# A change to a kernel

A Trainium2 kernel in Tile for eight cores. Each change is traced through the code before it is run; then its result is given, and at the end why.

## The inputs

From the reference program:

~~~python
kernel_name = 'mk_seq_postln_d1_jaxref_r4_95e708'
~~~

The reference program's inputs, by name, type and shape, before any split over the cores:

~~~text
L0_attn_x: bfloat16 [8, 512, 256]
L0_attn_Wq: bfloat16 [256, 256]
L0_attn_bq: bfloat16 [256]
L0_attn_Wk: bfloat16 [256, 256]
L0_attn_bk: bfloat16 [256]
L0_attn_Wv: bfloat16 [256, 256]
L0_attn_bv: bfloat16 [256]
L0_attn_Wo: bfloat16 [256, 256]
L0_attn_bo: bfloat16 [256]
L0_attn_head_mask: bfloat16 [16]
L0_ffn_wq: bfloat16 [256, 256]
L0_ffn_wk: bfloat16 [256, 256]
L0_ffn_wv: bfloat16 [256, 256]
L0_ffn_wo: bfloat16 [256, 256]
L0_ffn_w_router: bfloat16 [256, 8]
L0_ffn_wg: bfloat16 [8, 256, 704]
L0_ffn_wu: bfloat16 [8, 256, 704]
L0_ffn_wd: bfloat16 [8, 704, 256]
L0_ffn_g1: bfloat16 [256]
L0_ffn_g2: bfloat16 [256]
~~~

## The kernel

This version passes the check below.

~~~python
import numpy as np
import concourse.bass as bass
import concourse.tile as tile
from concourse import mybir
dt = mybir.dt
AF = mybir.ActivationFunctionType
ALU = mybir.AluOpType
AX = mybir.AxisListType
BF, F16, F32, U32 = dt.bfloat16, dt.float16, dt.float32, dt.uint32
PSUM = bass.MemoryType.PSUM
S, D, H, HD, E, HID = 512, 256, 16, 16, 8, 704
NT = S // 128
HC = [(i * 128, min(128, HID - i * 128)) for i in range(6)]
def input_shard_spec():
    return {"L0_attn_x": (("core_a", "core_b", "hbm"), None, None)}
def _tables():
    inv = 1.0 / 10000.0 ** (np.arange(0, HD, 2, dtype=np.float32) / HD)
    f = np.einsum("i,j->ij", np.arange(S, dtype=np.float32), inv).astype(np.float32)
    cos, sin = np.cos(f), np.sin(f)
    t = np.concatenate([cos, cos, -sin, sin], axis=1).astype(np.float32)
    return t.reshape(NT, 128, 32).transpose(1, 0, 2).copy()
def kernel(tc, ins, outs):
    nc = tc.nc
    g = {k[3:]: v for k, v in ins.items()}
    out = outs[0]
    from contextlib import ExitStack
    with ExitStack() as es, ExitStack() as blk:
        cp = es.enter_context(tc.tile_pool(name="const", bufs=1))
        wk = es.enter_context(tc.tile_pool(name="work", bufs=2))
        ps_s = es.enter_context(tc.tile_pool(name="ps_s", bufs=4, space=PSUM))
        ps_o = es.enter_context(tc.tile_pool(name="ps_o", bufs=1, space=PSUM))
        ps_m = es.enter_context(tc.tile_pool(name="ps_m", bufs=2, space=PSUM))
        ps_d = es.enter_context(tc.tile_pool(name="ps_d", bufs=1, space=PSUM))
        hp = es.enter_context(tc.tile_pool(name="hid", bufs=2))
        es1 = ExitStack()
        ap_ = es1.enter_context(tc.tile_pool(name="attn", bufs=1))
        pp = es1.enter_context(tc.tile_pool(name="ptile", bufs=3))
        blk.enter_context(tc.block(schedule_with_timeline_sim=True))
        x_l = g["attn_x"][0]
        xT = ap_.tile([128, 2, S], BF, name="xT")
        nc.sync.dma_start_transpose(xT[:], x_l)
        wT = ap_.tile([128, 2, 1024], BF, name="wT")
        for i, n in enumerate(["attn_Wk", "attn_Wq", "attn_Wv", "attn_Wo"]):
            o = {0: 256, 1: 0, 2: 512, 3: 768}[i]
            nc.sync.dma_start_transpose(wT[:, :, o:o + 256], g[n][:, :])
        x_n = ap_.tile([128, NT, D], BF, name="x_n")
        brow = cp.tile([1, 1024], BF, name="brow")
        for i, n in enumerate(["attn_bq", "attn_bk", "attn_bv", "attn_bo"]):
            nc.scalar.dma_start(out=brow[:, i * 256:(i + 1) * 256], in_=g[n].rearrange("(o d) -> o d", o=1))
        ones1 = cp.tile([1, 128], BF, name="ones1")
        nc.vector.memset(ones1[:], 1.0)
        import ml_dtypes
        tabd = nc.inline_tensor(_tables(), name="rope_tab")
        mkd = nc.inline_tensor(np.where(np.triu(np.ones((128, 128), bool), 1), -1e30, 0.0).astype(ml_dtypes.bfloat16), name="mask_d")
        iod = nc.inline_tensor(np.tile(np.arange(8, dtype=np.float32), (128, 1)), name="iota_d")
        wz = wk.tile([128, 512], BF, name="wz", bufs=1)
        nc.vector.memset(wz[:], 0.0)
        warm = ps_d.tile([128, 512], F32, name="dp")
        for _ in range(13):
            nc.tensor.matmul(warm[:], wz[:, 0:128], wz[:], start=True, stop=True)
        w2 = cp.tile([128, 2, 1024], BF, name="w2")
        gb = cp.tile([128, 2, D], BF, name="gb")
        hmask = cp.tile([128, H], BF, name="hmask")
        wr = cp.tile([128, 2, E], BF, name="wr")
        tab = cp.tile([128, NT, 32], F32, name="tab")
        cmask = cp.tile([128, 128], BF, name="cmask")
        iota8 = cp.tile([128, 8], F32, name="iota8")
        first_loads = nc.vector.tensor_scalar(wT[:, :, 0:256], wT[:, :, 0:256], 0.25, None, ALU.mult).ins
        late = ExitStack()
        late.enter_context(tc.issue_after(first_loads))
        nc.gpsimd.dma_start(out=x_n[:], in_=x_l.rearrange("(t p) d -> p t d", p=128))
        for i, n in enumerate(["ffn_wq", "ffn_wk", "ffn_wv", "ffn_wo"]):
            nc.gpsimd.dma_start(out=w2[:, :, i * 256:(i + 1) * 256], in_=g[n].rearrange("(c p) d -> p c d", p=128))
        for i, n in enumerate(["ffn_g1", "ffn_g2"]):
            nc.gpsimd.dma_start(out=gb[:, i, :], in_=g[n].rearrange("(o d) -> o d", o=1).broadcast_to([128, D]))
        nc.gpsimd.dma_start(out=hmask[:], in_=g["attn_head_mask"].rearrange("(o d) -> o d", o=1).broadcast_to([128, H]))
        nc.gpsimd.dma_start(out=wr[:], in_=g["ffn_w_router"].rearrange("(c p) e -> p c e", p=128))
        nc.gpsimd.dma_start(out=tab[:], in_=tabd[:, :, :])
        nc.gpsimd.dma_start(out=cmask[:], in_=mkd[:, :])
        nc.gpsimd.dma_start(out=iota8[:], in_=iod[:, :])
        late.close()
        idd = nc.inline_tensor(np.eye(128).astype(ml_dtypes.bfloat16), name="ident_d")
        ident = cp.tile([128, 128], BF, name="ident")
        nc.scalar.dma_start(out=ident[:], in_=idd[:, :])
        iomd = nc.inline_tensor(np.tile(np.arange(256, dtype=np.float32) - 256.0, (128, 1)).astype(ml_dtypes.bfloat16), name="iotam_d")
        iotam = cp.tile([128, 256], BF, name="iotam")
        with tc.issue_after(first_loads):
            nc.gpsimd.dma_start(out=iotam[:], in_=iomd[:, :])
        trid = nc.inline_tensor(np.triu(np.ones((128, 128)), 1).astype(ml_dtypes.bfloat16), name="tri_d")
        tri = cp.tile([128, 128], BF, name="tri")
        with tc.issue_after(first_loads):
            nc.gpsimd.dma_start(out=tri[:], in_=trid[:, :])
        ones = cp.tile([128, 128], BF, name="ones")
        nc.gpsimd.memset(ones[:], 1.0)
        c_eps = cp.tile([128, 2], F32, name="c_eps")
        nc.vector.memset(c_eps[:], -0.5)
        NE0 = E
        def moe_tiles(pool, es):
            return {e: (pool.tile([128, 2, 768], BF, name=f"wg{e}"), pool.tile([128, 2, 768], BF, name=f"wu{e}"),
                        pool.tile([128, 6, D], BF, name=f"wd{e}")) for e in es}
        mw = moe_tiles(cp, range(NE0))
        def load_expert(e):
            a, b, c = mw[e]
            for w in (a, b):
                nc.gpsimd.memset(w[:, :, HID:768], 0.0)
            nc.scalar.dma_start(out=a[:, :, 0:HID], in_=g["ffn_wg"][e].rearrange("(c p) h -> p c h", p=128))
            yield
            nc.scalar.dma_start(out=b[:, :, 0:HID], in_=g["ffn_wu"][e].rearrange("(c p) h -> p c h", p=128))
            yield
            nc.scalar.dma_start(out=c[:, 0:5, :], in_=g["ffn_wd"][e, 0:640, :].rearrange("(c p) d -> p c d", p=128))
            nc.scalar.dma_start(out=c[0:64, 5, :], in_=g["ffn_wd"][e, 640:704, :])
            yield
        nc.vector.tensor_scalar(brow[:, 0:256], brow[:, 0:256], 0.25, None, ALU.mult)
        nc.gpsimd.tensor_scalar(w2[:, :, 0:256], w2[:, :, 0:256], 0.25, None, ALU.mult)
        aug = [ap_.tile([128, 2, H, 64], BF, name=f"aug{t}") for t in range(3)]
        for t in range(3):
            nc.vector.memset(aug[t][:, :, :, 48:64], 0.0)
        qkT = [[ap_.tile([128, 16, 128], BF, name=f"qkT{l}{t}") for t in range(NT)] for l in range(2)]
        va = [[ap_.tile([128, H, 34], BF, name=f"va{l}{t}") for t in range(NT)] for l in range(2)]
        for l in range(2):
            for t in range(NT):
                nc.vector.memset(va[l][t][:, :, 32:34], 1.0)
        x1 = [cp.tile([128, D], F32, name=f"x1_{t}") for t in range(NT)]
        hres = [cp.tile([128, D], F32, name=f"h_{t}") for t in range(NT)]
        hnb = [cp.tile([128, D], BF, name=f"hnb{t}") for t in range(NT)]
        sel = [cp.tile([128, E], BF, name=f"sel{t}") for t in range(NT)]
        pm = [cp.tile([128, E], F32, name=f"pm{t}") for t in range(NT)]
        cnt = cp.tile([128, 2], F32, name="cnt")
        comb = [cp.tile([128, E], F32, name=f"comb{t}") for t in range(NT)]
        def rpow(dst, src, eps, n=1):
            t_ = wk.tile([128, n], F32, name="rp")
            nc.gpsimd.tensor_scalar(t_[:], src, eps, None, ALU.add)
            nc.gpsimd.tensor_tensor(dst, t_[:], c_eps[:, 0:n], ALU.pow)
        def make_aug(l, t, qk, pv):
            a = aug[(0, 2, 1, 0, 1, 2, 0, 1)[l * NT + t]]
            hi = a[:, :, :, 0:16]
            qk4 = qk.rearrange("p (a h) d -> p a h d", a=2)
            nc.scalar.copy(hi, qk4)
            eng = nc.gpsimd if l else nc.vector
            eng.tensor_tensor(a[:, 0, :, 16:32], qk4[:, 0], a[:, 0, :, 0:16], ALU.subtract)
            eng.tensor_tensor(a[:, 1, :, 32:48], qk4[:, 1], a[:, 1, :, 0:16], ALU.subtract)
            nc.gpsimd.tensor_copy(a[:, 0, :, 32:48], a[:, 0, :, 0:16])
            nc.gpsimd.tensor_copy(a[:, 1, :, 16:32], a[:, 1, :, 0:16])
            if l == 0 and t % 2 == 1:
                for w in range(2):
                    av = a[:, w].rearrange("p (b h) d -> p b (h d)", h=2)
                    tp = ps_m.tile([128, 8, 128], BF, name="mm")
                    for b in range(8):
                        nc.tensor.transpose(tp[:, b, :], av[:, b, :], ident[:])
                    (nc.vector.tensor_copy if w else nc.scalar.copy)(qkT[l][t][:, w * 8:w * 8 + 8, :], tp[:])
            else:
                nc.sync.dma_start_transpose(qkT[l][t][:], a[:].rearrange("p w h d -> p (w h d)"))
            v = va[l][t]
            nc.scalar.copy(v[:, :, 0:16], pv)
            nc.vector.tensor_tensor(v[:, :, 16:32], pv, v[:, :, 0:16], ALU.subtract)
        def qkv1(t):
            qk = ps_s.tile([128, 512], F32, name="sp")
            pv = ps_d.tile([128, 512], F32, name="dp")
            ts_ = slice(t * 128, (t + 1) * 128)
            for c in range(2):
                nc.tensor.matmul(qk[:], xT[:, c, ts_], wT[:, c, 0:512], start=(c == 0), stop=False)
            nc.tensor.matmul(qk[:], ones1[:], brow[:, 0:512], start=False, stop=True)
            for c in range(2):
                nc.tensor.matmul(pv[:, 0:256], xT[:, c, ts_], wT[:, c, 512:768], start=(c == 0), stop=False)
            nc.tensor.matmul(pv[:, 0:256], ones1[:], brow[:, 512:768], start=False, stop=True)
            make_aug(0, t, qk[:].rearrange("p (h d) -> p h d", d=16), pv[:, 0:256].rearrange("p (h d) -> p h d", d=16))
        def split_T(src, name, eng=nc.gpsimd, hi=None):
            hl = wk.tile([128, 2, D], BF, name="hl")
            hi = hl[:, 0] if hi is None else hi
            eng.tensor_copy(hi, src)
            eng.tensor_tensor(hl[:, 1], src, hi, ALU.subtract)
            parts = (hi, hl[:, 1])
            tp = ps_m.tile([128, 4, 128], BF, name="mm")
            for i in range(4):
                nc.tensor.transpose(tp[:, i, :], parts[i // 2][:, (i % 2) * 128:(i % 2) * 128 + 128], ident[:])
            dst = wk.tile([128, 4, 128], BF, name=name)
            nc.scalar.copy(dst[:], tp[:])
            return dst
        def shape(l, qb):
            return (NT, 4, 1) if l == 0 else (qb + 1, (16, 8, 4, 4)[qb], (4, 2, 1, 1)[qb])
        def front(l, qb, u, st):
            nk, nh, hb = shape(l, qb)
            w = nk * 128
            P = pp.tile([128, nh, w], F16, name="P", tag="P")
            for pr in range(nh // (2 * hb)):
                sp = [ps_s.tile([128, 512], F32, name="sp") for _ in range(2)]
                if l == 1:
                    for a in range(2):
                        dst = sp[a][:, 0:hb * w].rearrange("p (h k) -> p h k", h=hb)[:, :, qb * 128:w]
                        nc.tensor.matmul(dst, ident[:], cmask[:].unsqueeze(1).broadcast_to([128, hb, 128]), start=True, stop=False, skip_group_check=True)
                for hi_ in range(hb):
                    b = (u * nh) // 2 + pr * hb + hi_
                    for kb in range(nk):
                        for a in range(2):
                            r = slice(64 * a, 64 * a + 64)
                            nc.tensor.matmul(sp[a][:, hi_ * w + kb * 128:hi_ * w + (kb + 1) * 128], qkT[l][qb][r, b, :], qkT[l][kb][r, 8 + b, :],
                                             start=(l == 0 and kb == 0), stop=(kb == nk - 1), skip_group_check=True)
                for a in range(2):
                    nm = wk.tile([128, 4], F32, name="nm", bufs=8)
                    nc.vector.tensor_reduce(nm[:, 0:hb], sp[a][:, 0:hb * w].rearrange("p (h k) -> p h k", h=hb), AX.X, ALU.max, negate=True)
                    for hi_ in range(hb):
                        st["exp"] = nc.scalar.activation(P[:, (pr * hb + hi_) * 2 + a, :], sp[a][:, hi_ * w:(hi_ + 1) * w], AF.Exp, bias=nm[:, hi_:hi_ + 1], scale=1.0)
                yield
            PT = pp.tile([128, nh * nk, 128], F16, name="PT", tag="PT")
            nc.sync.dma_start_transpose(PT[:], P[:].rearrange("p a k -> p (a k)"))
            st["PT", u] = PT
        def back(l, qb, u, st):
            nk, nh, hb = shape(l, qb)
            PT = st["PT", u]
            for hh in range(nh):
                h = u * nh + hh
                if h == 0:
                    st["O"] = wk.tile([128, H, 16], F32, name="O")
                if h % 8 == 0:
                    st["o_ps"] = ps_o.tile([128, 8, 34], F32, name="o_ps")
                O, o_ps = st["O"], st["o_ps"]
                for kb in range(nk):
                    nc.tensor.matmul(o_ps[:, h % 8, :], PT[:, hh * nk + kb, :], va[l][kb][:, h, :],
                                     start=(h % 8 == 0 and kb == 0), stop=(kb == nk - 1), skip_group_check=True)
                if h % 8 < 7:
                    continue
                oh = h // 8
                rc = wk.tile([128, 8], F32, name="rc")
                nc.vector.reciprocal(rc[:], o_ps[:, :, 32])
                if l == 0:
                    nc.gpsimd.tensor_tensor(rc[:], rc[:], hmask[:, oh * 8:oh * 8 + 8], ALU.mult)
                os_ = wk.tile([128, 8, 16], F32, name="os")
                nc.vector.tensor_reduce(os_[:], o_ps[:, :, 0:32].rearrange("p h (two d) -> p h d two", two=2), AX.X, ALU.add)
                nc.gpsimd.tensor_tensor(O[:, oh * 8:oh * 8 + 8, :], os_[:], rc[:].unsqueeze(2).broadcast_to([128, 8, 16]), ALU.mult)
        def proj(OT, w, o, bias, res=None):
            y = ps_m.tile([128, 512], F32, name="mm")
            for i in range(4):
                nc.tensor.matmul(y[:, 0:256], OT[:, i, :], w[:, i % 2, o:o + 256], start=(i == 0), stop=(i == 3 and bias is None))
            if bias is not None:
                nc.tensor.matmul(y[:, 0:256], ones1[:], bias, start=False, stop=False)
                nc.tensor.matmul(y[:, 0:256], ident[:], res, start=False, stop=True)
            return y
        def mid(t, O):
            OT = split_T(O[:].rearrange("p h d -> p (h d)"), "OT")
            yield
            yield
            y = proj(OT, wT, 768, brow[:, 768:1024], x_n[:, t, :])
            r = y[:, 0:256]
            st = wk.tile([128, 6], F32, name="st")
            mv = wk.tile([128, 2], F32, name="mv")
            nc.vector.bn_stats(st[:], r)
            nc.vector.bn_aggr(mv[:], st[:])
            yield
            rs = wk.tile([128, 4], F32, name="rs")
            rpow(rs[:, 0:1], mv[:, 1:2], 1e-5)
            yield
            nc.vector.tensor_scalar(x1[t][:], r, mv[:, 0:1], rs[:, 0:1], ALU.subtract, ALU.mult)
            nc.gpsimd.tensor_scalar(rs[:, 1:2], rs[:, 0:1], rs[:, 0:1], mv[:, 1:2], ALU.mult, ALU.mult)
            rpow(rs[:, 2:3], rs[:, 1:2], 1e-6)
            rn = wk.tile([128, D], F32, name="rn")
            yield
            nc.vector.scalar_tensor_tensor(rn[:], x1[t][:], rs[:, 2:3], gb[:, 0, :], ALU.mult, ALU.mult)
            rT = split_T(rn[:], "rT")
            yield
            yield
            qk = ps_m.tile([128, 512], F32, name="mm")
            pv = ps_m.tile([128, 512], F32, name="mm")
            for i in range(4):
                nc.tensor.matmul(qk[:], rT[:, i, :], w2[:, i % 2, 0:512], start=(i == 0), stop=(i == 3))
            for i in range(4):
                nc.tensor.matmul(pv[:, 0:256], rT[:, i, :], w2[:, i % 2, 512:768], start=(i == 0), stop=(i == 3))
            yield
            qk4 = qk[:].rearrange("p (h two d) -> p h two d", two=2, d=8)
            t1 = wk.tile([128, 32, 2, 8], F32, name="t1", bufs=1)
            t2 = wk.tile([128, 32, 2, 8], F32, name="t2", bufs=1)
            tabt = tab[:, t, :].rearrange("p (k two d) -> p k two d", k=2, two=2)
            nc.vector.tensor_tensor(t1[:], qk4, tabt[:, 0].unsqueeze(1).broadcast_to([128, 32, 2, 8]), ALU.mult)
            for j in range(2):
                nc.vector.tensor_tensor(t2[:, :, j, :], qk4[:, :, 1 - j, :], tabt[:, 1, j].unsqueeze(1).broadcast_to([128, 32, 8]), ALU.mult)
            nc.gpsimd.tensor_tensor(t1[:], t1[:], t2[:], ALU.add)
            yield
            make_aug(1, t, t1[:].rearrange("p h two d -> p h (two d)"), pv[:, 0:256].rearrange("p (h d) -> p h d", d=16))
        def post(t, O):
            OT = split_T(O[:].rearrange("p h d -> p (h d)"), "OT", nc.vector if t == 3 else nc.gpsimd)
            yield
            yield
            y = proj(OT, w2, 768, None)
            h = hres[t]
            nc.vector.tensor_tensor(h[:], y[:, 0:256], x1[t][:], ALU.add)
            st = wk.tile([128, 6], F32, name="st")
            mv = wk.tile([128, 2], F32, name="mv")
            nc.vector.bn_stats(st[:], h[:])
            nc.vector.bn_aggr(mv[:], st[:])
            yield
            rs = wk.tile([128, 4], F32, name="rs")
            nc.vector.scalar_tensor_tensor(rs[:, 1:2], mv[:, 0:1], mv[:, 0:1], mv[:, 1:2], ALU.mult, ALU.add)
            rpow(rs[:, 2:3], rs[:, 1:2], 1e-6)
            hn = wk.tile([128, D], F32, name="rn")
            yield
            nc.vector.scalar_tensor_tensor(hn[:], h[:], rs[:, 2:3], gb[:, 1, :], ALU.mult, ALU.mult)
            hT = split_T(hn[:], "rT", nc.vector if t == 3 else nc.gpsimd, hnb[t][:])
            yield
            yield
            lp = ps_m.tile([128, 512], F32, name="mm")
            for i in range(4):
                nc.tensor.matmul(lp[:, 0:E], hT[:, i, :], wr[:, i % 2, :], start=(i == 0), stop=(i == 3))
            lg = wk.tile([128, E], F32, name="lg")
            nc.vector.tensor_copy(lg[:], lp[:, 0:E])
            yield
            mx = wk.tile([128, 8], F32, name="mx")
            ix = wk.tile([128, 8], U32, name="ix")
            nc.vector.max_with_indices(mx[:], ix[:], lg[:])
            ixf = wk.tile([128, 2], F32, name="ixf")
            nc.vector.tensor_copy(ixf[:], ix[:, 0:2])
            yield
            m1 = wk.tile([128, E], F32, name="m1")
            nc.vector.tensor_scalar(m1[:], iota8[:], ixf[:, 0:1], None, ALU.is_equal)
            nc.vector.scalar_tensor_tensor(sel[t][:], iota8[:], ixf[:, 1:2], m1[:], ALU.is_equal, ALU.add)
            yield
            po = ps_m.tile([128, 512], F32, name="mm")
            odd = t % 2 == 1
            nc.tensor.matmul(po[:, 0:E], tri[:], sel[t][:], start=True, stop=not odd)
            if odd:
                nc.tensor.matmul(po[:, 0:E], ones[:], sel[t - 1][:], start=False, stop=True)
                for i in range(2):
                    nc.tensor.matmul(po[:, E:2 * E], ones[:], sel[t - 1 + i][:], start=(i == 0), stop=(i == 1))
            nc.vector.scalar_tensor_tensor(pm[t][:], sel[t][:], -256.0, po[:, 0:E], ALU.mult, ALU.add)
            if odd:
                nc.vector.tensor_reduce(cnt[:, t // 2:t // 2 + 1], po[:, E:2 * E], AX.X, ALU.max)
            yield
            df = wk.tile([128, 4], F32, name="df")
            nc.vector.tensor_tensor(df[:, 0:1], mx[:, 0:1], mx[:, 1:2], ALU.subtract)
            nc.scalar.activation(df[:, 1:2], df[:, 0:1], AF.Tanh, scale=0.5)
            yield
            sc = 0.25 if t < 2 else 0.5
            nc.vector.tensor_scalar(df[:, 2:3], df[:, 1:2], sc, sc, ALU.mult, ALU.add)
            nc.vector.tensor_scalar(df[:, 3:4], df[:, 1:2], -sc, sc, ALU.mult, ALU.add)
            yield
            c1 = wk.tile([128, E], F32, name="c1")
            nc.vector.tensor_scalar(c1[:], iota8[:], ixf[:, 0:1], df[:, 2:3], ALU.is_equal, ALU.mult)
            nc.vector.tensor_scalar(comb[t][:], iota8[:], ixf[:, 1:2], df[:, 3:4], ALU.is_equal, ALU.mult)
            nc.vector.tensor_tensor(comb[t][:], comb[t][:], c1[:], ALU.add)
            nc.gpsimd.tensor_tensor(hres[t][:], hres[t][:], x1[t][:], ALU.add)
        def moe_steps(base):
            live, accs = {}, {}
            def gather(n):
                gr, e = divmod(n, E)
                gw = hp.tile([128, 2, 2, 128], BF, name="gw")
                io = iotam[:, base:base + 128]
                for i in range(2):
                    t = 2 * gr + i
                    nc.vector.tensor_scalar(gw[:, i, 0, :], io, pm[t][:, e:e + 1], None, ALU.is_equal)
                    nc.gpsimd.tensor_scalar(gw[:, i, 1, :], io, pm[t][:, e:e + 1], comb[t][:, e:e + 1], ALU.is_equal, ALU.mult)
                xp = ps_m.tile([128, 512], F32, name="mm")
                for c in range(2):
                    for i in range(2):
                        nc.tensor.matmul(xp[:, c * 128:(c + 1) * 128], hnb[2 * gr + i][:, c * 128:(c + 1) * 128], gw[:, i, 0, :], start=(i == 0), stop=(i == 1), skip_group_check=True)
                for i in range(2):
                    nc.tensor.matmul(xp[:, 256 + i * 128:384 + i * 128], gw[:, i, 1, :], ident[:], start=True, stop=True, skip_group_check=True)
                xw = hp.tile([128, 4, 128], BF, name="xw", bufs=4)
                nc.scalar.copy(xw[:].rearrange("p a f -> p (a f)"), xp[:])
                live[n] = [xw]
            def gate_up(n):
                gr, e = divmod(n, E)
                wg, wu, wd = mw[e]
                xw = live[n][0]
                hT = hp.tile([128, 6, 128], BF, name="hT")
                def cols(dst, o, wt, c):
                    for k in range(2):
                        nc.tensor.matmul(dst[:, o:o + 128], wt[:, k, c * 128:(c + 1) * 128], xw[:, k, :], start=(k == 0), stop=(k == 1), skip_group_check=True)
                for part in range(2):
                    gp = ps_s.tile([128, 512], F32, name="sp")
                    if part == 0:
                        up = ps_s.tile([128, 512], F32, name="sp")
                        for c in range(4):
                            cols(gp, c * 128, wg, c)
                        for c in range(4):
                            cols(up, c * 128, wu, c)
                        n_ = 512
                        g_, u_ = gp[:], up[:]
                        h_ = hT[:, 0:4, :].rearrange("p c f -> p (c f)")
                    else:
                        for c in range(2):
                            cols(gp, c * 128, wg, 4 + c)
                        for c in range(2):
                            cols(gp, 256 + c * 128, wu, 4 + c)
                        n_ = 256
                        g_, u_ = gp[:, 0:256], gp[:, 256:512]
                        h_ = hT[:, 4:6, :].rearrange("p c f -> p (c f)")
                    sl = wk.tile([128, 512], F32, name="sl")
                    if gr == 0:
                        nc.scalar.activation(sl[:, 0:n_], g_, AF.Tanh, scale=0.5)
                        nc.vector.scalar_tensor_tensor(sl[:, 0:n_], sl[:, 0:n_], 1.0, g_, ALU.add, ALU.mult)
                    else:
                        nc.scalar.activation(sl[:, 0:n_], g_, AF.Silu)
                    nc.vector.tensor_tensor(h_, u_, sl[:, 0:n_], ALU.mult)
                live[n].append(hT)
            def down(n):
                gr, e = divmod(n, E)
                wd, hT = mw[e][2], live[n][1]
                dp = ps_m.tile([128, 512], F32, name="mm")
                for c, (o, n_) in enumerate(HC):
                    nc.tensor.matmul(dp[:, 0:256], hT[0:n_, c, :], wd[0:n_, c, :], start=(c == 0), stop=(c == 5))
                eo = hp.tile([128, D], BF, name="eo")
                (nc.vector.tensor_copy if gr else nc.scalar.copy)(eo[:], dp[:, 0:256])
                live[n].append(eo)
            def scatter(n):
                gr, e = divmod(n, E)
                xw, _, eo = live.pop(n)
                if e == 0:
                    accs[gr] = ps_d.tile([128, 512], F32, name="dp")
                accp = accs[gr]
                for i in range(2):
                    nc.tensor.matmul(accp[:, i * 256:(i + 1) * 256], xw[:, 2 + i, :], eo[:], start=(e == 0 and i == 0), stop=(e == E - 1), skip_group_check=True)
                if e == E - 1:
                    for i in range(2):
                        h = hres[2 * gr + i]
                        nc.vector.tensor_tensor(h[:], accp[:, i * 256:(i + 1) * 256], h[:], ALU.add)
            N = 2 * E
            for i in range(-2, N + 1):
                if i + 2 < N:
                    gather(i + 2)
                if 0 <= i + 1 < N:
                    gate_up(i + 1)
                if 0 <= i < N:
                    down(i)
                if 0 <= i - 1:
                    scatter(i - 1)
                yield i
        for t in (0, 2, 1, 3):
            qkv1(t)
        import itertools
        loads = itertools.chain(*[load_expert(e) for e in range(NE0)])
        units = [(l, qb, u) for l, qb in ((0, 0), (0, 1), (0, 2), (0, 3), (1, 0), (1, 1), (1, 2), (1, 3)) for u in range(16 // shape(l, qb)[1])]
        state = {(l, qb): {} for l in range(2) for qb in range(NT)}
        chains, pend, done = [], [], set()
        def tick():
            for c in list(chains):
                if c[0][0] == 1 and any(d[0][0] == 0 for d in chains):
                    continue
                try:
                    with tc.high_priority():
                        next(c[1])
                except StopIteration:
                    chains.remove(c)
                    done.add(c[0])
        def n_mid():
            return any(c[0][0] == 0 for c in chains)
        def finish_back():
            l, qb, u = pend.pop(0)
            back(l, qb, u, state[l, qb])
            if u == 16 // shape(l, qb)[1] - 1:
                O = state[l, qb]["O"]
                chains.append(((l, qb), (post if l else mid)(qb, O)))
        for n, (l, qb, u) in enumerate(units):
            if l == 1:
                while any((0, t) not in done for t in range(qb + 1)):
                    if not any(c[0][0] == 0 for c in chains):
                        finish_back()
                    tick()
            for _ in front(l, qb, u, state[l, qb]):
                tick()
            if n >= 2:
                if n >= 5:
                    with tc.issue_after(state[l, qb]["exp"].ins):
                        next(loads, None)
            pend.append((l, qb, u))
            if len(pend) > 2:
                finish_back()
            tick()
            if l == 1 and n_mid():
                for _ in range(1):
                    tick()
        steps = moe_steps(0)
        at = [-3]
        def moe_tick(last):
            if (1, 1) in done and at[0] < last:
                at[0] = next(steps)
        while pend:
            finish_back()
            tick()
            moe_tick(E - 3)
        for _ in loads:
            pass
        while chains:
            tick()
            moe_tick(E - 3)
        for _ in steps:
            pass
        flag = cp.tile([128, 1], dt.int32, name="flag")
        nc.vector.tensor_tensor(flag[:], cnt[:, 0:1], cnt[:, 1:2], ALU.max)
        rv = nc.values_load(flag[0:1, 0:1], min_val=0, max_val=256)
        blk.close()
        with tc.If(rv > 128):
            for _ in moe_steps(128):
                pass
        blk.enter_context(tc.block(schedule_with_timeline_sim=True))
        es1.close()
        mp = es.enter_context(tc.tile_pool(name="moe", bufs=1))
        mine = [mp.tile([128, D], BF, name=f"mine{t}") for t in range(NT)]
        for t in range(NT):
            r = hres[t]
            st = wk.tile([128, 6], F32, name="st")
            mv = wk.tile([128, 2], F32, name="mv")
            nc.vector.bn_stats(st[:], r[:])
            nc.vector.bn_aggr(mv[:], st[:])
            rs = wk.tile([128, 4], F32, name="rs")
            rpow(rs[:, 0:1], mv[:, 1:2], 1e-5)
            nc.vector.tensor_scalar(mine[t][:], r[:], mv[:, 0:1], rs[:, 0:1], ALU.subtract, ALU.mult)
        every = [mp.tile([128, 8, D], BF, name=f"every{t}") for t in range(NT)]
        with tc.collective(replica_groups=[list(range(8))], shared_outs=[e_[:] for e_ in every], sems=NT) as cc:
            for t in range(NT):
                cc.remote_dma_broadcast_einops(every[t][:], mine[t][:], remote_sem=cc.sems[t], repeat="R p f -> S p R f")
            for t in range(NT):
                cc.wait_inc(cc.sems[t], 16, acquire=[every[t][:]])
        for t in range(NT):
            eng = nc.sync if t % 2 == 0 else nc.scalar
            eng.dma_start(out=out[:, t * 128:(t + 1) * 128, :].rearrange("r p d -> p r d"), in_=every[t][:])
~~~

## The check

Each version is built for the chip and then run in the instruction-level simulator with its race detector on. The run must end, and the outputs must be finite and agree with the reference within bounds. A version can fail by a data race, a semaphore race, a deadlock, NaN or inf, wrong values, a read of memory that it has not written, or a refusal by the build. The simulator fills memory that was never written with NaN and refuses most reads of bytes that still belong to an earlier tile. Tile gives a tile its slot at its first write; tiles of one tag take their slots in the order in which the code first writes them, while other ready work may be reordered; a deadlock over slots is found when the kernel is built. The race detector takes semaphore waits and drains, with what follows from them, as order. Queue order serves between TensorE's matmuls and transposes, except in the row-tile case below; on another engine it does not order a compute instruction's write after an earlier compute instruction's read, whatever the distance. It also counts as data races, when nothing orders them, two engines on one PSUM bank and 32-partition quadrant, reads included; two matmuls from different row tiles of one tiling mode into one bank and quadrant; and two Pool instructions in which different Q7 cores both read or both write the same 16 partitions, the cores being counted from each operand's start partition. A wait on an engine's compute instruction covers its earlier compute instructions. Most reads of SBUF or PSUM bytes last written under another tensor's name are refused, padding included.

## Change 1, to the kernel above

~~~diff
--- before.py
+++ after.py
@@ -103,6 +103,7 @@
             a, b, c = mw[e]
             for w in (a, b):
                 nc.gpsimd.memset(w[:, :, HID:768], 0.0)
+            nc.gpsimd.memset(c[64:128, 5, :], 0.0)
             nc.scalar.dma_start(out=a[:, :, 0:HID], in_=g["ffn_wg"][e].rearrange("(c p) h -> p c h", p=128))
             yield
             nc.scalar.dma_start(out=b[:, :, 0:HID], in_=g["ffn_wu"][e].rearrange("(c p) h -> p c h", p=128))
@@ -336,11 +337,11 @@
             nc.vector.tensor_scalar(comb[t][:], iota8[:], ixf[:, 1:2], df[:, 3:4], ALU.is_equal, ALU.mult)
             nc.vector.tensor_tensor(comb[t][:], comb[t][:], c1[:], ALU.add)
             nc.gpsimd.tensor_tensor(hres[t][:], hres[t][:], x1[t][:], ALU.add)
-        def moe_steps(base):
+        def make_moe(base, pools):
             live, accs = {}, {}
             def gather(n):
                 gr, e = divmod(n, E)
-                gw = hp.tile([128, 2, 2, 128], BF, name="gw")
+                gw = pools[0].tile([128, 2, 2, 128], BF, name="gw")
                 io = iotam[:, base:base + 128]
                 for i in range(2):
                     t = 2 * gr + i
@@ -352,14 +353,14 @@
                         nc.tensor.matmul(xp[:, c * 128:(c + 1) * 128], hnb[2 * gr + i][:, c * 128:(c + 1) * 128], gw[:, i, 0, :], start=(i == 0), stop=(i == 1), skip_group_check=True)
                 for i in range(2):
                     nc.tensor.matmul(xp[:, 256 + i * 128:384 + i * 128], gw[:, i, 1, :], ident[:], start=True, stop=True, skip_group_check=True)
-                xw = hp.tile([128, 4, 128], BF, name="xw", bufs=4)
+                xw = pools[0].tile([128, 4, 128], BF, name="xw", bufs=4)
                 nc.scalar.copy(xw[:].rearrange("p a f -> p (a f)"), xp[:])
                 live[n] = [xw]
             def gate_up(n):
                 gr, e = divmod(n, E)
                 wg, wu, wd = mw[e]
                 xw = live[n][0]
-                hT = hp.tile([128, 6, 128], BF, name="hT")
+                hT = pools[0].tile([128, 6, 128], BF, name="hT")
                 def cols(dst, o, wt, c):
                     for k in range(2):
                         nc.tensor.matmul(dst[:, o:o + 128], wt[:, k, c * 128:(c + 1) * 128], xw[:, k, :], start=(k == 0), stop=(k == 1), skip_group_check=True)
@@ -394,9 +395,9 @@
                 gr, e = divmod(n, E)
                 wd, hT = mw[e][2], live[n][1]
                 dp = ps_m.tile([128, 512], F32, name="mm")
-                for c, (o, n_) in enumerate(HC):
-                    nc.tensor.matmul(dp[:, 0:256], hT[0:n_, c, :], wd[0:n_, c, :], start=(c == 0), stop=(c == 5))
-                eo = hp.tile([128, D], BF, name="eo")
+                for c in range(6):
+                    nc.tensor.matmul(dp[:, 0:256], hT[:, c, :], wd[:, c, :], start=(c == 0), stop=(c == 5))
+                eo = pools[0].tile([128, D], BF, name="eo")
                 (nc.vector.tensor_copy if gr else nc.scalar.copy)(eo[:], dp[:, 0:256])
                 live[n].append(eo)
             def scatter(n):
@@ -411,6 +412,9 @@
                     for i in range(2):
                         h = hres[2 * gr + i]
                         nc.vector.tensor_tensor(h[:], accp[:, i * 256:(i + 1) * 256], h[:], ALU.add)
+            return gather, gate_up, down, scatter
+        def moe_steps(fns):
+            gather, gate_up, down, scatter = fns
             N = 2 * E
             for i in range(-2, N + 1):
                 if i + 2 < N:
@@ -466,7 +470,8 @@
             if l == 1 and n_mid():
                 for _ in range(1):
                     tick()
-        steps = moe_steps(0)
+        cur = [hp]
+        steps = moe_steps(make_moe(0, cur))
         at = [-3]
         def moe_tick(last):
             if (1, 1) in done and at[0] < last:
@@ -480,20 +485,25 @@
         while chains:
             tick()
             moe_tick(E - 3)
-        for _ in steps:
-            pass
-        flag = cp.tile([128, 1], dt.int32, name="flag")
-        nc.vector.tensor_tensor(flag[:], cnt[:, 0:1], cnt[:, 1:2], ALU.max)
-        rv = nc.values_load(flag[0:1, 0:1], min_val=0, max_val=256)
+        while at[0] < E:
+            at[0] = next(steps)
+        flag = cp.tile([128, 2], dt.int32, name="flag")
+        nc.vector.tensor_copy(flag[:], cnt[:])
+        rv = [nc.values_load(flag[0:1, i:i + 1], min_val=0, max_val=256) for i in range(2)]
         blk.close()
-        with tc.If(rv > 128):
-            for _ in moe_steps(128):
-                pass
-        blk.enter_context(tc.block(schedule_with_timeline_sim=True))
         es1.close()
         mp = es.enter_context(tc.tile_pool(name="moe", bufs=1))
         mine = [mp.tile([128, D], BF, name=f"mine{t}") for t in range(NT)]
-        for t in range(NT):
+        every = [mp.tile([128, 8, D], BF, name=f"every{t}") for t in range(NT)]
+        op = es.enter_context(tc.tile_pool(name="over", bufs=2))
+        cur[0] = es.enter_context(tc.tile_pool(name="hid2", bufs=2))
+        def overflow(gr):
+            with tc.If(rv[gr] > 128):
+                fns = make_moe(128, [op])
+                for n in range(gr * E, gr * E + E):
+                    for f in fns:
+                        f(n)
+        def final(t):
             r = hres[t]
             st = wk.tile([128, 6], F32, name="st")
             mv = wk.tile([128, 2], F32, name="mv")
@@ -502,12 +512,28 @@
             rs = wk.tile([128, 4], F32, name="rs")
             rpow(rs[:, 0:1], mv[:, 1:2], 1e-5)
             nc.vector.tensor_scalar(mine[t][:], r[:], mv[:, 0:1], rs[:, 0:1], ALU.subtract, ALU.mult)
-        every = [mp.tile([128, 8, D], BF, name=f"every{t}") for t in range(NT)]
-        with tc.collective(replica_groups=[list(range(8))], shared_outs=[e_[:] for e_ in every], sems=NT) as cc:
-            for t in range(NT):
-                cc.remote_dma_broadcast_einops(every[t][:], mine[t][:], remote_sem=cc.sems[t], repeat="R p f -> S p R f")
-            for t in range(NT):
-                cc.wait_inc(cc.sems[t], 16, acquire=[every[t][:]])
-        for t in range(NT):
-            eng = nc.sync if t % 2 == 0 else nc.scalar
-            eng.dma_start(out=out[:, t * 128:(t + 1) * 128, :].rearrange("r p d -> p r d"), in_=every[t][:])
+        def finish(gr, between):
+            ts = (2 * gr, 2 * gr + 1)
+            for t in ts:
+                final(t)
+            with tc.collective(replica_groups=[list(range(8))], shared_outs=[every[t][:] for t in ts], sems=2) as cc:
+                for i, t in enumerate(ts):
+                    cc.remote_dma_broadcast_einops(every[t][:], mine[t][:], remote_sem=cc.sems[i], repeat="R p f -> S p R f")
+                between()
+                for i, t in enumerate(ts):
+                    cc.wait_inc(cc.sems[i], 16, acquire=[every[t][:]])
+            for t in ts:
+                eng = nc.sync if t % 2 == 0 else nc.scalar
+                eng.dma_start(out=out[:, t * 128:(t + 1) * 128, :].rearrange("r p d -> p r d"), in_=every[t][:])
+        def more():
+            while at[0] < E + 5:
+                at[0] = next(steps)
+        overflow(0)
+        blk.enter_context(tc.block(schedule_with_timeline_sim=True))
+        finish(0, more)
+        for _ in steps:
+            pass
+        blk.close()
+        overflow(1)
+        blk.enter_context(tc.block(schedule_with_timeline_sim=True))
+        finish(1, lambda: None)
~~~

### Trace

1. The hunks, in the diff's order.
   - `load_expert` gains `nc.gpsimd.memset(c[64:128, 5, :], 0.0)`, on Pool, on `wd{e}` partitions 64 to 127, 512 bytes each.
   - `moe_steps(base)` splits into `make_moe(base, pools)` and `moe_steps(fns)`; tags gw, xw, hT and eo come from `pools[0]`.
   - `down` contracts 128 rows for all six chunks.
   - The main run stops at `at[0] == E`, and `flag` becomes [128, 2] with two loaded values.
   - `es1.close()` moves ahead of the If; pools "over" and "hid2" are added.
   - One If over 16 steps becomes two over 8. One collective with 4 semaphores becomes two with 2, and some of the remaining MoE steps run between the first send and its waits.

2. `down`: does chunk 5 read unwritten rows? `hT[:, 5, :]` comes from `cols(gp, c*128, wg, 5)`, whose weight columns are 640:768, with 704:768 zeroed by the two older memsets. M is 128, so PSUM rows 64 to 127 are exact zeros. In group 0, tanh(0)=0 and (0+1)*0=0; in group 1, Silu(0)=0; multiplied by `up` this stays 0. `wd[64:128, 5, :]` is zeroed by the new memset, and `wd[0:64, 5, :]` by DMA. Every row is written under its own name, and the products are 0*0. Values hold.

3. Generator trips. First: i=-2 does gather(0). i=-1 does gather(1), gate_up(0). Middle: i=8 does gather(10), gate_up(9), down(8), scatter(7), then yields 8. `while at[0] < E` stops exactly there, so group 0 is scattered and hres[0], hres[1] are updated. `more` takes i=9 to 13, which opens `accs[1]` at scatter(8). The trailing loop takes 14 to 16, ending with scatter(15). No step is lost.

4. Is `ps_d` tag dp, with one buffer, held across the If? accs[0] is last read by the adds at scatter(7), and accs[1] is first written at i=9. overflow(0) takes dp in between with its own `accs`, for n=0..7, and drops it. overflow(1) comes after scatter(15). The single slot is handed on in code order, so no slot cycle appears.

5. Tiles alive across blocks: live[8] holds xw, hT and eo, live[9] xw and hT, live[10] xw, all in `hp`. `cur[0]` then names hid2, and later calls allocate there. `hp` belongs to `es` and stays open. Inside the Ifs "over" has xw at 4 and the rest at 2, and each n runs all four functions before the next, so one live tile per tag is enough.

6. Space. Closing attn and ptile frees roughly 85 KiB per partition. The new tiles are mine at 2 KiB, every at 16, over at about 10 and hid2 at about 10, some 38 KiB. This fits with wide margin.

7. Overflow meaning. cnt column 0 is written by post(1), column 1 by post(3), both before `flag`. `tensor_copy` F32 to int32 on VectorE is an ordinary cast. Group gr tests rv[gr] and runs n = gr*8 to gr*8+7 with iotam columns 128:256, then `final` reads hres. Each group's add precedes its statistics.

8. Collectives. mine[0], mine[1] are written by `final` before the first send; mine[2], mine[3] before the second. The waits keep 16 per semaphore. `more()` touches neither `every` nor `mine`. How the second collective obtains its semaphores and ready signals lies outside the printed lines, so no fault is concluded. The DMA transposes all stand in the first block, and the first remote destination is placed in memory freed from the attention pools.

9. The new memset and its Pool neighbours. For each e the code emits, on Pool:
   `nc.gpsimd.memset(w[:, :, HID:768], 0.0)` for a, the same for b, then `nc.gpsimd.memset(c[64:128, 5, :], 0.0)`.
   The first two start at partition 0: core 4 writes partitions 64-79, core 5 80-95, core 6 96-111, core 7 112-127. The third starts at partition 64. Counted from the operand's start, core 0 writes 64-79, core 1 80-95, core 2 96-111, core 3 112-127. Thus different cores write the same 16-partition groups, a pair the check names as a data race unless ordered.

10. Is the pair ordered by anything? The bytes differ (three tiles), so dependency tracking by accesses finds no edge and has no reason to emit a wait. The DMAs following wait on these memsets, but on the Activation queue; that gives Pool no wait. Program order does not help: the Trainium skill's GPSIMD page says a core starts the next Pool instruction as soon as its own share is done, so consecutive Pool instructions are no barrier. Before the change every printed Pool compute operand started at partition 0, so core k always met group k; this is the first that does not.

11. Could scheduling separate them? They become ready together, and any other full-height Pool write nearby, such as the split_T copies or `t1` adds, forms the same pair. A wait that covers the earlier memset, or a drain, would have to fall between each pair. With eight experts this would be needed eight times, before and after. Only a rule inside the builder for this core mapping, not visible here, would add the wait.

12. Weighing. The arithmetic, the step counts, slots and space all close. The collective's internals remain unseen, and are a lesser risk. The fault met first is the Pool write pair in `load_expert`, during the attention phase, well before any collective and on nearly every schedule. The forecast is a data race between the full-height memset and the memset that starts at partition 64.

Verdict before the run: it fails with a data race (chance of passing: 32 in 100).

### Result

The version passed the check.

## Why change 1 passed

A near version deadlocked:

~~~text
concourse.bass_interp.DeadlockException: Deadlock detected!
Tile xw_3723 (needed by I-3724, InstTensorCopy from kernel.py::357) is waiting for a slot of tag 'xw' (without tag= or offset=, a tile's tag is its name) of pool 'hid' (bufs=4); all of that tag's slots are held by xw_2920, xw_2981, xw_3040, xw_3663.
Tile mm_3818 (needed by I-3819, InstMatmult from kernel.py::399) is waiting for a slot of tag 'mm' (without tag= or offset=, a tile's tag is its name) of pool 'ps_m' (bufs=2); all of that tag's slots are held by mm_3716, mm_3775.
If the tiles on a line above must be live at the same time, raise bufs= for their tag or give some of them another tag.
[cut]
~~~

From that version to this one (the hunks that bear on the fault; 2 others are left out):

~~~diff
--- before.py
+++ after.py
@@ -338,9 +338,9 @@
             nc.vector.tensor_tensor(comb[t][:], comb[t][:], c1[:], ALU.add)
             nc.gpsimd.tensor_tensor(hres[t][:], hres[t][:], x1[t][:], ALU.add)
-        def make_moe(base, hp):
+        def make_moe(base, pools):
             live, accs = {}, {}
             def gather(n):
                 gr, e = divmod(n, E)
-                gw = hp.tile([128, 2, 2, 128], BF, name="gw")
+                gw = pools[0].tile([128, 2, 2, 128], BF, name="gw")
                 io = iotam[:, base:base + 128]
                 for i in range(2):
@@ -354,5 +354,5 @@
                 for i in range(2):
                     nc.tensor.matmul(xp[:, 256 + i * 128:384 + i * 128], gw[:, i, 1, :], ident[:], start=True, stop=True, skip_group_check=True)
-                xw = hp.tile([128, 4, 128], BF, name="xw", bufs=4)
+                xw = pools[0].tile([128, 4, 128], BF, name="xw", bufs=4)
                 nc.scalar.copy(xw[:].rearrange("p a f -> p (a f)"), xp[:])
                 live[n] = [xw]
@@ -471,5 +471,6 @@
                 for _ in range(1):
                     tick()
-        steps = moe_steps(make_moe(0, hp))
+        cur = [hp]
+        steps = moe_steps(make_moe(0, cur))
         at = [-3]
         def moe_tick(last):
@@ -496,7 +497,8 @@
         every = [mp.tile([128, 8, D], BF, name=f"every{t}") for t in range(NT)]
         op = es.enter_context(tc.tile_pool(name="over", bufs=2))
+        cur[0] = es.enter_context(tc.tile_pool(name="hid2", bufs=2))
         def overflow(gr):
             with tc.If(rv[gr] > 128):
-                fns = make_moe(128, op)
+                fns = make_moe(128, [op])
                 for n in range(gr * E, gr * E + E):
                     for f in fns:
~~~

The riskiest place is the pipeline of `moe_steps`, cut at `while at[0] < E` and resumed in `more` after `overflow(0)`. The xw tiles of gather(8), (9) and (10) cross that boundary.

In the near version all steps draw on `hp`. Counting emitted instructions identifies `xw_2920`, `xw_2981` and `xw_3040` as those three, `xw_3663` as gather(11), and the waiting `xw_3723` as gather(12). `mm_3716` and `mm_3775` are the `xp` of gather(12) and (13); `mm_3818` is `dp` of down(11).

This closes a cycle. `xw_3723` needs a slot. Only gather(11)'s could still return, after scatter(11), which needs down(11). That needs an `mm` slot, but both hold `xp` tiles awaiting copies into new xw tiles.

The rule, taken from the message: tiles carried past the boundary still hold their slots, leaving one usable xw slot of `bufs=4`. That scatter(8) had run is likely, since down(10) had already left its `mm` slot. Why those slots stay held is not printed.

`cur[0] = es.enter_context(tc.tile_pool(name="hid2", bufs=2))`, with `pools[0].tile(...)` read at call time, gives later gathers four fresh slots. `hp` keeps the three carried xw tiles, with the carried hT of 9 and eo of 8, and is asked for nothing more. In the original kernel all steps ended before `blk.close()`.

The trace in hindsight. The forecast was wrong. Steps 9 to 12 made a race of `nc.gpsimd.memset(c[64:128, 5, :], 0.0)` beside memsets starting at partition 0. The core mapping is right and the hazard on trn2 is real. Step 10, however, assumed that disjoint bytes mean no wait; step 11 conceded that a builder rule could add one, and step 12 still ranked the race first. Step 10 also said that the DMAs that follow wait on these memsets, yet they write other columns or rows of the tiles than the memsets do, and nothing printed shows such a wait. The pass shows that no unordered pair was reported; whether a wait ordered it or something else did is not shown by the printed lines. Tile's stated duty to generate all semaphores was reason for lower confidence.

Step 5 listed the xw tiles crossing the blocks correctly and saw `hid2`, but checked only that `hp` stays open. It also counted hT of 8 as alive, although its last read, in down(8), comes before the boundary. It never asked why a second pool appears, or counted three carried xw tiles against `bufs=4` and two `mm` slots. `cur[0]` being reassigned between steps 8 and 9 pointed at that place. The counts in steps 3 and 6 hold.

To carry over. When a software pipeline is cut by a block boundary or an If, count per tag the tiles still live across it, and check that the resumed part can run with only the remaining slots or has a pool of its own.
